# Transformer block with rotary attention and a ternary-weight gated feed-forward layer

A Trainium2 kernel in raw Bass for eight cores, and a series of changes to it. Each change is traced through the code, then its result is given.

The program records one instruction list per engine in `Rec` objects and replays them; order between engines comes only from tokens, pairs of a semaphore and a count, that `wait` turns into semaphore waits. The first phase normalizes the rows, projects V, then projects K and Q, where `rope_tail`, `square` and `norm` form a software pipeline over rotating `ro` and `sq` buffers. The attention phase walks block pairs of sixteen heads and interleaves output-projection groups from `fillq` with second layer-norm work from `vq`. The last projection window then runs while quantized activations are transposed into `xiT`. The feed-forward phase forms `h` in stripes, stores it in `d_h`, and reloads it with `q_load` for requantization and the down projection.

## The inputs

The reference program's inputs, by name, type and shape, before any split over the cores:

~~~text
L0_attn_x: float32 [4, 4096, 2048]
L0_attn_Wq: float32 [2048, 2048]
L0_attn_bq: float32 [2048]
L0_attn_Wk: float32 [2048, 2048]
L0_attn_bk: float32 [2048]
L0_attn_Wv: float32 [2048, 2048]
L0_attn_bv: float32 [2048]
L0_attn_Wo: float32 [2048, 2048]
L0_attn_bo: float32 [2048]
L0_ffn_w_gate: float32 [8192, 2048]
L0_ffn_w_up: float32 [8192, 2048]
L0_ffn_w_down: float32 [2048, 8192]
~~~

## The kernel

This version passes the check below. Parts that the changes do not touch are left out, as marked.

~~~python
import numpy as np
from contextlib import ExitStack
import concourse.bass as bass
import concourse.mybir as mybir
from concourse.bass_utils import run_bass_kernel_spmd
F32 = mybir.dt.float32
BF16 = mybir.dt.bfloat16
FP8 = mybir.dt.float8e4
I32 = mybir.dt.int32
AF = mybir.ActivationFunctionType
ALU = mybir.AluOpType
AX = mybir.AxisListType
D = 2048
S = 4096
NH = 16
DH = 128
DF = 8192
OWN = 2048
NIC = D // 128
NW_OWN = OWN // 512
NW_KV = S // 512
NKB = S // 128
TWO_PI = 2.0 * np.pi
CH = float(np.round(TWO_PI * 2 ** 11) * 2.0 ** -11)
CM = float(np.round((TWO_PI - CH) * 2 ** 25) * 2.0 ** -25)
CL = float(np.round((TWO_PI - CH - CM) * 2 ** 39) * 2.0 ** -39)
CR = float(np.float32(TWO_PI - CH - CM - CL))
IH = float(np.float32(1.0 / TWO_PI))
IL = float(np.float32(1.0 / TWO_PI - IH))
PH = float(np.float32(np.pi / 2))
PM2 = float(np.float32(np.pi / 2 - PH))
PL2 = float(np.float32(np.pi / 2 - PH - PM2))
PIM = float(np.nextafter(np.float32(np.pi), np.float32(0.0)))
MAGIC = float(3 * 2 ** 51)
RND = float(3 * 2 ** 22)
SCALE = float(np.float32(1.0 / np.sqrt(128.0)))
class _RInst:
    __slots__ = ("incs",)
    def __init__(self):
        self.incs = []
    def then_inc(self, sem, val=1):
        self.incs.append((sem, val))
        return self
class Rec:
    FUSE = ("tensor_tensor", "tensor_scalar", "scalar_tensor_tensor", "tensor_copy",
            "tensor_reduce", "reciprocal", "memset", "activation")
    def __init__(self, name):
        self.name = name
        self.ops = []
        self.seen = {}
    def _op(self, meth, *a, **k):
        inst = _RInst()
        self.ops.append((meth, a, k, inst))
        return inst
    def __getattr__(self, meth):
        if meth.startswith("_") or meth in ("name", "ops", "seen", "replay"):
            raise AttributeError(meth)
        return lambda *a, **k: self._op(meth, *a, **k)
# ... lines 59 to 78 left out
    def __init__(self, h, name):
        self.h = h
        self.name = name
        self.v = 0
    def inc(self, inst, n=1):
        inst.then_inc(self.h, n)
        self.v += n
        return self.v
def build_program(upto=99):
    nc = bass.Bass("TRN2", target_bir_lowering=False)
    d_xkv = nc.dram_tensor("xkv", [S, D], F32, kind="ExternalInput")
    d_WqT = nc.dram_tensor("WqT", [D, D], F32, kind="ExternalInput")
    d_WkT = nc.dram_tensor("WkT", [D, D], F32, kind="ExternalInput")
    d_WvT = nc.dram_tensor("WvT", [D, D], F32, kind="ExternalInput")
    d_WoT = nc.dram_tensor("WoT", [D, D], F32, kind="ExternalInput")
    d_bqT = nc.dram_tensor("bqT", [128, NH], F32, kind="ExternalInput")
    d_bkT = nc.dram_tensor("bkT", [128, NH], F32, kind="ExternalInput")
    d_bqS = nc.dram_tensor("bqS", [128, NH], F32, kind="ExternalInput")
    d_bkS = nc.dram_tensor("bkS", [128, NH], F32, kind="ExternalInput")
    d_bvb = nc.dram_tensor("bvb", [128, D], F32, kind="ExternalInput")
    d_bob = nc.dram_tensor("bob", [128, D], F32, kind="ExternalInput")
    d_wgT = nc.dram_tensor("wgT", [D, DF], F32, kind="ExternalInput")
    d_wuT = nc.dram_tensor("wuT", [D, DF], F32, kind="ExternalInput")
    d_wdT = nc.dram_tensor("wdT", [DF, D], F32, kind="ExternalInput")
    d_qpos = nc.dram_tensor("qpos", [1, OWN], F32, kind="ExternalInput")
    d_pos = nc.dram_tensor("pos", [1, NKB + 128], F32, kind="ExternalInput")
    d_kpos = nc.dram_tensor("kpos", [128, NKB], F32, kind="ExternalInput")
    d_jcol = nc.dram_tensor("jcol", [128, 1], F32, kind="ExternalInput")
    d_sgn = nc.dram_tensor("sgn", [128, 1], F32, kind="ExternalInput")
    d_ident = nc.dram_tensor("ident", [128, 128], F32, kind="ExternalInput")
    d_out = nc.dram_tensor("out", [OWN, D], F32, kind="ExternalOutput")
    d_xlnkv = nc.dram_tensor("xlnkv", [S, D], BF16)
    d_qT = nc.dram_tensor("qTd", [D, OWN], BF16)
    d_kT = nc.dram_tensor("kTd", [D, S], BF16)
    d_v = nc.dram_tensor("vd", [NH, 128, NKB, 128], BF16)
    d_x1 = nc.dram_tensor("x1d", [OWN, D], F32)
    d_xint = nc.dram_tensor("xintd", [OWN, D], BF16)
    d_h = nc.dram_tensor("hd", [NW_OWN, DF // 512, 128, 2048], F32)
    d_w0 = nc.dram_tensor("w0d", [16, 128, 1024], FP8)
    d_wdt = nc.dram_tensor("wdtd", [4, 8, 128, 4096], FP8)
    Y = Rec("sync")
    T = Rec("tensor")
    V = Rec("vector")
    Sc = Rec("scalar")
    G = Rec("gpsimd")
    RECS = [Y, T, V, Sc, G]
    st = ExitStack()
    sems = []
    def mksem(name):
        s = Sem(st.enter_context(nc.semaphore(name)), name)
        sems.append(s)
        return s
    sT = mksem("sT")
    sV = mksem("sV")
    sS = mksem("sS")
    sG = mksem("sG")
    dm = {n: mksem("d_" + n) for n in
          ["misc", "x0", "x1", "xt0", "xt1", "w0", "st0", "st1", "q0", "q1",
           "kv0", "kv1", "c0", "c1", "h0", "h1", "o0", "o1", "p0", "p1",
           "g0", "g1", "u0", "u1", "dd0", "dd1", "wr0", "wr1", "wr2", "tn0",
           "tn1", "wa0", "wa1", "wb0", "wb1", "gx0", "gx1", "gs0", "gs1", "gi",
           "W0", "W1", "W2", "xl0", "xl1", "xl2", "ls0", "ls1", "bv", "bv1", "bv2", "kv2", "kv3", "tw", "ts", "wg0", "wg1", "wg2", "wg3", "l0", "l1", "l2", "wd0", "wd1", "wd2", "wd3",
           "xi0", "xi1", "xi2", "xi3", "ob0", "ob1", "ob2", "ob3", "vs0", "vs1", "vs2", "vs3",
           "r0", "r1", "r2"] + [f"t{w}" for w in range(8)]}
    def wait(rec, *toks):
        for sem, val in toks:
            if val > rec.seen.get(sem.name, 0):
                rec.seen[sem.name] = val
                rec.wait_ge(sem.h, val)
    def barrier_all():
        for r in RECS:
            wait(r, *[(s, s.v) for s in sems])
    sb = lambda name, shape, dt: st.enter_context(nc.sbuf_tensor(name, shape, dt))
# ... lines 152 to 163 left out
    sbA = lambda name, shape, dt: pA.enter_context(nc.sbuf_tensor(name, shape, dt))
# ... lines 165 to 170 left out
    sb01 = lambda name, shape, dt: p01.enter_context(nc.sbuf_tensor(name, shape, dt))
# ... lines 172 to 183 left out
    big = [st.enter_context(nc.psum_tensor(f"big{i}", [128, 1024], F32)) for i in range(2)]
    pb = [big[i // 2][:, (i % 2) * 512:(i % 2 + 1) * 512] for i in range(4)]
    pb += [st.enter_context(nc.psum_tensor(f"pb{i}", [128, 512], F32))[:] for i in (4, 5)]
    prel = [(sT, 0)] * 8
    def vop(meth, *a, **k):
        wait(V, (sV, sV.v))
        return sV.inc(getattr(V, meth)(*a, **k))
    def sop(meth, *a, **k):
        wait(Sc, (sS, sS.v))
        return sS.inc(getattr(Sc, meth)(*a, **k))
    def gop(meth, *a, **k):
        wait(G, (sG, sG.v))
        return sG.inc(getattr(G, meth)(*a, **k))
    def top(meth, *a, **k):
        return sT.inc(getattr(T, meth)(*a, **k))
    gop("memset", g_ones_row[:], 1.0)
    gop("memset", g_ones_col[:], 1.0)
    gop("memset", g_onesb[:], 1.0)
    gop("memset", g_sel[:], 0.0)
    gop("memset", g_sel[:, 15:16], 1.0)
    gop("memset", g_Bd[:], 0.0)
    gop("memset", g_c10k[:], 10000.0)
    gop("memset", g_c127[:], 127.0)
    gop("memset", g_sxinv[:], 0.0)
    memtok = (sG, sG.v)
    def mean_of(mi, col, bank, free, tot):
        b_swn, b_tau, b_ntau = wstats[mi]
        wait(T, (sV, sV.v), free)
        top("matmul", bank[0:1, 0:1], col, g_ones_col[:], start=True, stop=True)
        wait(V, (sT, sT.v))
        vop("tensor_scalar", tot, bank[0:1, 0:1], 1.0 / (D * DF), 1e-5, ALU.mult, ALU.max)
        wait(T, (sV, sV.v))
        top("matmul", bank[:, 0:1], g_ones_row[:], tot, start=True, stop=True)
        wait(V, (sT, sT.v))
        vop("tensor_scalar", b_swn[:], bank[:, 0:1], -1.0, None, ALU.mult)
        vop("tensor_scalar", b_tau[:], bank[:, 0:1], 0.5, None, ALU.mult)
        vop("tensor_scalar", b_ntau[:], bank[:, 0:1], -0.5, None, ALU.mult)
    kvR = att[:, 0:18432]
    qTb = [att[:, 18432 + i * 512:18944 + i * 512] for i in range(3)]
    Eb = [att[:, 19968 + i * 1024:20992 + i * 1024] for i in range(4)]
    ctxT0 = att[:, 24064:32256]
    hsem = [dm["kv0"], dm["kv1"], dm["xt0"], dm["kv2"], dm["kv3"]]
    heads = [(t, h) for t in range(NW_OWN) for h in range(NH)]
    htok = {}
    hdone = {}
    LAST3 = 3 * NH - 1
    def kv_of(n):
        if n <= LAST3:
            b = (n % 3) * 6144
            return kvR[:, b:b + 3072], kvR[:, b + 3072:b + 6144], n % 3
        b = ((n - LAST3 - 1) % 2) * 8192
        return kvR[:, b:b + 4096], kvR[:, b + 4096:b + 8192], 3 + (n - LAST3 - 1) % 2
    def load_head(n):
# ... lines 237 to 248 left out
        W = 1024 * (t + 1)
# ... lines 250 to 255 left out
    with ExitStack() as p1:
        sb1 = lambda name, shape, dt: p1.enter_context(nc.sbuf_tensor(name, shape, dt))
        banks = pb + [p1.enter_context(nc.psum_tensor(f"p1b{i}", [128, 512], F32))[:]
# ... lines 259 to 276 left out
        NEARLY = 28
        xslot = [b % 3 if b < NEARLY else b % 2 for b in range(NKB)]
        lslot = [b % 2 if b < NEARLY else 0 for b in range(NKB)]
        def x_load(b):
            xsem[xslot[b]].inc(Sc.dma_start(xb[xslot[b]], d_xkv.ap()[b * 128:(b + 1) * 128, :]),
                               16)
        def x_load_after(b):
            later = [c for c in range(b + 1, NKB) if xslot[c] == xslot[b]]
            if later:
                x_load(later[0])
# ... lines 287 to 294 left out
        def bv_load(g, *frees):
            wait(Y, *frees)
            bvsem[g].inc(Y.dma_start(bvbuf[g], d_bvb.ap()[:, g * 512:(g + 1) * 512]), 16)
            return (bvsem[g], bvsem[g].v)
# ... lines 299 to 302 left out
        KQ = [(k, g) for k in ("k", "q") for g in range(8)]
        WV = [W0f, W1f, W2f, W1f]
        WSRC = {"v": d_WvT, "k": d_WkT, "q": d_WqT}
# ... lines 306 to 311 left out
        def W_load(u, *frees):
            wait(G, *frees)
            cw = 512 if u[0] == "v" else 256
            for part in range(4):
                src = WSRC[u[0]].ap()[part * 512:(part + 1) * 512,
                                      u[1] * cw:(u[1] + 1) * cw].rearrange(
                    "(c p) o -> p c o", p=128)
                dst = wbuf[u][:, part * 4 * cw:(part + 1) * 4 * cw].rearrange(
                    "p (c o) -> p c o", c=4)
                wsm[u].inc(G.dma_start(dst, src), 16)
            wtok[u] = (wsm[u], wsm[u].v)
# ... lines 323 to 343 left out
        def ln_stats(b):
            sl = xslot[b]
            st3 = lnS[:, (b % 3) * 32:(b % 3 + 1) * 32]
            wait(V, (xsem[sl], xsem[sl].v))
            for i in range(4):
                sV.inc(V.bn_stats(st3[:, i * 6:(i + 1) * 6], xb[sl][:, i * 512:(i + 1) * 512]))
            vop("bn_aggr", st3[:, 24:26], st3[:, 0:24])
            vop("tensor_scalar", st3[:, 26:27], st3[:, 25:26], 1e-5, None, ALU.add)
            wait(Sc, (sV, sV.v))
            sop("activation", st3[:, 27:28], st3[:, 26:27], AF.Ln)
            sop("activation", st3[:, 28:29], st3[:, 27:28], AF.Exp, bias=0.0, scale=-0.5)
            return (sS, sS.v)
        def ln_norm(b, rtok):
            sl = xslot[b]
            so = lslot[b]
            st3 = lnS[:, (b % 3) * 32:(b % 3 + 1) * 32]
            wait(V, rtok)
            vop("scalar_tensor_tensor", st3[:, 29:30], st3[:, 24:25], -1.0, st3[:, 28:29],
                ALU.mult, ALU.mult)
# ... lines 363 to 402 left out
        def v_unit(b, g):
# ... lines 404 to 418 left out
            if vfree[e]:
                wait(V, vfree[e])
            sV.inc(V.tensor_tensor(vo[e], banks[bk], bvbuf[g], ALU.add))
            bankfree[bk] = (sV, sV.v)
# ... lines 423 to 458 left out
        def wa_load():
            k = wi[0]
            if k >= len(items):
                return
            wi[0] += 1
            sl = k % 2
            wait(Y, wfree[sl])
            wsem[sl].inc(Y.dma_start(wat[sl], items[k][1]), 16)
            wpend.append((k, (wsem[sl], wsem[sl].v)))
        def wa_reduce():
# ... lines 469 to 473 left out
            if sl == 0:
                wait(V, tok, *([wcoltok[0]] if j == 0 and k else []))
                sV.inc(V.tensor_reduce(wcol[:, j // 2:j // 2 + 1], wat[sl], AX.X, ALU.add,
                                       apply_absolute_value=True))
                wfree[sl] = (sV, sV.v)
            else:
                wait(Sc, tok, *([wcoltok[0]] if j == 1 and k > 1 else []))
                sS.inc(Sc.activation(wat[sl], wat[sl], AF.Abs,
                                     accum_out=wcol[:, 32 + j // 2:33 + j // 2]))
# ... lines 483 to 489 left out
        def wa_step():
            wa_reduce()
# ... lines 492 to 501 left out
        NT = NKB + 128
        def tables():
# ... lines 504 to 511 left out
            nbank[0] += 1
            wait(T, tok, bankfree[bk], postok)
            top("matmul", banks[bk][:, 0:1], g_ones_row[:], tsm[0:1, 1:2], start=True, stop=True)
            top("matmul", banks[bk][:, 128:128 + NT], g_ones_row[:], posr, start=True,
# ... lines 516 to 565 left out
        def table_block(b, which):
            sinP, cosP = ttab[:, NKB:NT], ttab[:, NT + NKB:2 * NT]
            tab, c0 = (Ctab, 0) if which == 0 else (Stab, 64)
            out = tab[:, b * 128:(b + 1) * 128]
            vop("tensor_scalar", out, cosP, tbase[:, c0 + b:c0 + b + 1], None, ALU.mult)
            vop("scalar_tensor_tensor", out, sinP, tbase[:, c0 + 32 + b:c0 + 33 + b], out,
                ALU.mult, ALU.add)
# ... lines 573 to 603 left out
        vop("tensor_copy", identf, g_ident[:])
        nmtok = (sV, sV.v)
        pN = banks[7]
        pNfree = [(sV, sV.v)]
        qsfree = [(sV, sV.v)] * 2
        rofree = [[(sV, sV.v)]] * 3
        sqfree = [(sV, sV.v)] * 3
        rsem = [dm["r0"], dm["r1"], dm["r2"]]
        ropeq = []
        sqq = []
        normq = []
        wait(Sc, vend)
        def rope_tail():
            i, kind, h, w, nw, qtok, bk = ropeq.pop(0)
            e, e3 = i % 2, i % 3
            bT, bs = (g_bkT, g_bkS) if kind == "k" else (g_bqT, g_bqS)
            c0 = w * 512 if kind == "k" else w * 1024
            wait(V, qtok)
            sV.inc(V.scalar_tensor_tensor(t1[e], banks[bk], bT[:, h:h + 1],
                                          Ctab[:, c0:c0 + 512], ALU.add, ALU.mult))
            bankfree[bk] = (sV, sV.v)
            vop("scalar_tensor_tensor", t2, qs[e], bs[:, h:h + 1], Stab[:, c0:c0 + 512],
                ALU.add, ALU.mult)
            qsfree[e] = (sV, sV.v)
            wait(V, *rofree[e3])
            vop("tensor_tensor", ro[e3], t1[e], t2, ALU.add)
            rtok = (sV, sV.v)
            wait(Y, rtok)
            dst = d_kT if kind == "k" else d_qT
            rsem[e3].inc(Y.dma_start(
                dst.ap()[h * 128:(h + 1) * 128, w * 512:(w + 1) * 512], ro[e3]), 16)
            sqq.append((i, kind, h, w, nw, rtok, (rsem[e3], rsem[e3].v)))
        def square():
            i, kind, h, w, nw, rtok, dtok = sqq.pop(0)
            e3 = i % 3
            wait(Sc, rtok, sqfree[e3])
            sS.inc(Sc.activation(sq[e3], ro[e3], AF.Square))
            rofree[e3] = [dtok, (sS, sS.v)]
            normq.append((i, kind, h, w, nw, (sS, sS.v)))
        def norm():
            i, kind, h, w, nw, stok = normq.pop(0)
            e3 = i % 3
            wait(T, stok)
            if w == 0:
                wait(T, pNfree[0])
            top("matmul", pN, g_sel[:, 15 - w:143 - w], sq[e3],
                start=(w == 0), stop=(w == nw - 1))
            sqfree[e3] = (sT, sT.v)
            if w == nw - 1:
                wait(V, (sT, sT.v))
                nm = nmk if kind == "k" else nmq
                vop("tensor_reduce", nm[0:16, h:h + 1], pN[0:16, :], AX.X, ALU.max)
                pNfree[0] = (sV, sV.v)
        i = 0
# ... lines 658 to 660 left out
        for gi, u in enumerate(KQ):
# ... lines 662 to 672 left out
            for hh in range(2):
                h = g * 2 + hh
                for w in range(nw):
# ... lines 676 to 684 left out
                    sT.inc(m)
                    mtok = (sT, sT.v)
                    e = i % 2
                    wait(Sc, mtok, qsfree[e])
                    sS.inc(Sc.activation(qs[e][0:64, :], banks[bk][64:128, :], AF.Identity))
                    sS.inc(Sc.activation(qs[e][64:128, :], banks[bk][0:64, :], AF.Identity))
                    qtok = (sS, sS.v)
                    ropeq.append((i, kind, h, w, nw, qtok, bk))
                    if len(ropeq) > 1:
                        rope_tail()
                    if len(sqq) > 1:
                        square()
                    if len(normq) > 1:
                        norm()
                    wa_step()
                    i += 1
            wlast[gi] = (sT, sT.v)
        while ropeq:
            rope_tail()
        while sqq:
            square()
        while normq:
            norm()
        while wpend:
            wa_reduce()
        wait(T, (sV, sV.v), *[bankfree[b] for b in (3, 4)])
# ... lines 711 to 731 left out
    NTB = OWN // 128
    with ExitStack() as p2:
        p2l = ExitStack()
        p2r = ExitStack()
        sb2 = lambda name, shape, dt: p2l.enter_context(nc.sbuf_tensor(name, shape, dt))
        sb3 = lambda name, shape, dt: p2r.enter_context(
            nc.sbuf_tensor(name, shape, dt, side="right"))
        sbk = lambda name, shape, dt: p2.enter_context(
            nc.sbuf_tensor(name, shape, dt, side="right"))
        pb67 = [st.enter_context(nc.psum_tensor(f"p2b{i}", [128, 512], F32)) for i in (6, 7)]
# ... lines 742 to 754 left out
        NEB = 4
        LAG = 3
# ... lines 757 to 762 left out
        def wo_load(parts):
            for _ in range(parts):
                if wopart[0] < 16:
                    part = wopart[0]
                    wopart[0] += 1
                    wsem.inc(G.dma_start(Wosb[:, part * D:(part + 1) * D],
                                         d_WoT.ap()[part * 128:(part + 1) * 128, :]), 16)
        dm["misc"].inc(Y.dma_start(g_bob[:], d_bob.ap()), 16)
        bobtok = (dm["misc"], dm["misc"].v)
        def pairs_of(t):
            diag = [(8 * t + j, 8 * t + 4 + j, j * 128) for j in range(4)]
            full = [(2 * i, 2 * i + 1, None) for i in range(4 * t)]
            return [p for i in range(4) for p in (diag[i:i + 1] + full[i:i + 1])] + full[4:]
# ... lines 776 to 780 left out
        ctxdone = {}
        wofree = {}
        xsem = [dm["gx0"], dm["gx1"]]
        x1sem = [dm["gs0"], dm["gs1"]]
        xisem = dm["gi"]
        xrfree = [(sV, 0), (sV, 0)]
        x1free = [[], []]
        xifree = []
        xistored = {}
        xrtok = {}
        vq = []
        def xr_load(tb):
            if tb >= NTB:
                return
            sl = tb % 2
            r = ((tb // 4) * 8 + tb % 4) * 128
            wait(G, xrfree[sl])
            xsem[sl].inc(G.dma_start(xres[sl][:], d_xkv.ap()[r:r + 128, :]), 16)
            tok = (xsem[sl], xsem[sl].v)
            def add_bo():
                wait(V, tok, bobtok)
                xrtok[tb] = (sV, vop("tensor_tensor", xres[sl][:], xres[sl][:], g_bob[:],
                                     ALU.add))
            return add_bo
        def ln2(tb):
            sl = tb % 2
            x1 = x1b[sl]
            mx, mn, a, b, s6, s7 = [c[:] for c in cw]
            mean = bag[sl][:, 0:1]
            var = bag[sl][:, 1:2]
            def store_x1():
                wait(G, (sV, sV.v))
                x1sem[sl].inc(G.dma_start(d_x1.ap()[tb * 128:(tb + 1) * 128, :], x1[:]), 16)
            def stats(i):
                def f():
                    if i == 0:
                        store_x1()
                    vop("bn_stats", bst[:, i * 6:(i + 1) * 6], x1[:, i * 512:(i + 1) * 512])
                return f
            def aggr():
                vop("bn_aggr", bag[sl][:], bst[:])
                vop("tensor_scalar", rs[sl][:], var, 1e-5, None, ALU.add)
                wait(Sc, (sV, sV.v))
                sop("activation", rs[sl][:], rs[sl][:], AF.Ln)
                sop("activation", rs[sl][:], rs[sl][:], AF.Exp, bias=0.0, scale=-0.5)
            def fmax():
                vop("tensor_reduce", mx, x1[:], AX.X, ALU.max)
            def fmin():
                vop("tensor_reduce", mn, x1[:], AX.X, ALU.min)
            def cols():
                vop("tensor_tensor", a, mx, mean, ALU.subtract)
                vop("tensor_tensor", b, mean, mn, ALU.subtract)
                vop("tensor_tensor", a, a, b, ALU.max)
                wait(V, (sS, sS.v))
                vop("tensor_tensor", a, a, rs[sl][:], ALU.mult)
                vop("tensor_scalar", a, a, 1e-5, None, ALU.max)
                vop("tensor_scalar", g_sxinv[:, tb:tb + 1], a, g_rec127[:], None, ALU.mult)
                vop("reciprocal", b, g_sxinv[:, tb:tb + 1])
                vop("tensor_tensor", s6, rs[sl][:], b, ALU.mult)
                vop("tensor_tensor", s7, mean, s6, ALU.mult)
                vop("tensor_scalar", s7, s7, -1.0, None, ALU.mult)
            def scale():
                wait(V, (x1sem[sl], x1sem[sl].v))
                vop("tensor_scalar", x1[:], x1[:], s6, s7, ALU.mult, ALU.add)
            def rnd():
                wait(V, *xifree)
                vop("tensor_scalar", xib[:], x1[:], RND, -RND, ALU.add, ALU.add)
                x1free[sl] = [(sV, sV.v)]
                wait(G, (sV, sV.v))
                xisem.inc(G.dma_start(d_xint.ap()[tb * 128:(tb + 1) * 128, :], xib[:]), 16)
                xifree[:] = [(xisem, xisem.v)]
                xistored[tb] = (xisem, xisem.v)
            return [stats(0), stats(1), stats(2), stats(3), aggr, fmax, fmin, cols, scale, rnd]
        def wo_group(w, g, bank):
            tbl, dmc = g // 4, g % 4
            tb = w * 4 + tbl
            def mm(c):
                def f():
                    if c == NH - 1:
                        wait(T, ctxdone[(w, NH - 1)])
                    if c == 0:
                        wait(T, (wsem, wsem.v), ctxdone[(w, NH - 2)])
                        if bank in wofree:
                            wait(T, wofree[bank])
                    m = T.matmul(WOB[bank],
                                 ctxT[w % 2][:, c * 512 + tbl * 128:c * 512 + (tbl + 1) * 128],
                                 Wosb[:, c * D + dmc * 512:c * D + (dmc + 1) * 512],
                                 start=(c == 0), stop=(c == NH - 1))
                    if c == NH - 1:
                        sT.inc(m)
                        if g == 15:
                            ctxTfree[w % 2] = (sT, sT.v)
                        evac()
                return f
            def evac():
                if tb not in xrtok:
                    pend.pop(tb)()
                wait(V, (sT, sT.v), xrtok[tb], *(x1free[tb % 2] if dmc == 0 else []))
                vop("tensor_tensor", x1b[tb % 2][:, dmc * 512:(dmc + 1) * 512], WOB[bank],
                    xres[tb % 2][:, dmc * 512:(dmc + 1) * 512], ALU.add)
                wofree[bank] = (sV, sV.v)
                if dmc == 3:
                    xrfree[tb % 2] = (sV, sV.v)
                    vq.extend(ln2(tb))
                    nxt = xr_load(tb + 2)
                    if nxt:
                        pend[tb + 2] = nxt
            return [mm(c) for c in range(NH)]
        WOB = {0: psum_o[:], 1: pb[0], 2: pb[1], 3: pb[2], 4: pb[3]}
        pend = {0: xr_load(0), 1: xr_load(1)}
        fillq = []
        ngrp = [0]
        def groups_at(t, h):
            if t == 1:
                return 0 if h < 4 else 1 + (h % 3 == 0)
            return 0 if h == 0 else 1 + (h == NH - 1)
        steps = []
        for n, (t, h) in enumerate(heads):
            pl = pairs_of(t)
            for i, pr in enumerate(pl):
                steps.append((n, t, h, i, len(pl), pr))
        done = []
        epi = []
# ... lines 904 to 928 left out
        def epilogue():
            n, t, h, tok = epi.pop(0)
            r = rinv
            wait(Sc, tok)
            wait(Sc, ctxfree[(n + 1) % 2])
            sop("activation", r[:], psum_s[:], AF.Identity)
# ... lines 935 to 951 left out
        def tern0(j, step):
# ... lines 953 to 961 left out
            elif step == 1:
                wait(V, (dm["tw"], dm["tw"].v))
                vop("tensor_scalar", twp[:], twf[:], tau[:], None, ALU.is_gt)
            else:
# ... lines 966 to 973 left out
        for g in range(len(steps) + LAG):
            if g < len(steps):
# ... lines 976 to 987 left out
                if i == 0:
                    wait(T, htok[n])
                lo = c0 or 0
                for half, kk in enumerate((ka, kb)):
# ... lines 992 to 1004 left out
                if c0 is not None:
# ... lines 1006 to 1009 left out
                    etok = (sV, sV.v)
                done.append(etok)
                for _ in range(fillrate):
                    if fillq:
                        fillq.pop(0)()
            if g >= LAG:
                consume(g - LAG)
            if epi:
                epilogue()
            if g < 96 and g % 6 == 5:
                wait(G, (sS, sS.v))
                wo_load(1)
            if g in (8, 16):
                mi = g // 8 - 1
                vop("tensor_tensor", g_wtot[:, 2 * mi:2 * mi + 1], g_wtot[:, 2 * mi:2 * mi + 1],
                    g_wtot[:, 2 * mi + 1:2 * mi + 2], ALU.add)
                mean_of(mi, g_wtot[:, 2 * mi:2 * mi + 1], psum_o, (sV, sV.v),
                        g_wtot[0:1, 4 + mi:5 + mi])
                wofree[0] = (sV, sV.v)
            if vq and (g >= len(steps) or steps[g][5][2] is None):
                vq.pop(0)()
        wofree.update({b: scfree[0] for b in (1, 2)})
        wofree.update({b: scfree[1] for b in (3, 4)})
        attn = [(s, s.v) for s in (sT, sS, sV)] + [tstok[0]]
        p2l.close()
        pA.close()
        NFW = DF // 512
        NTOK = OWN // 128
        pbx = pb + [p[:] for p in pb67]
        p4 = st.enter_context(ExitStack())
        sb4 = lambda name, shape, dt: p4.enter_context(nc.sbuf_tensor(name, shape, dt))
# ... lines 1041 to 1047 left out
        sbf = lambda name, shape, dt: p4f.enter_context(nc.sbuf_tensor(name, shape, dt))
        wg0 = sbf("p4_wg0", [128, 2 * NIC * 512], FP8)
        wgt, wut = [wg0[:, 0:8192]], [wg0[:, 8192:16384]]
        xiT = [sbf(f"p4_xiT{w}", [128, NIC * 512], BF16) for w in range(2)]
        Cg = sbf("p4_Cg", [128, OWN], F32)
        for e in (Y, G, V, Sc):
            wait(e, *attn)
        for j in range(16):
            ob = (wgt, wut)[j % 2][0]
            dm["dd1"].inc(Y.dma_start(ob[:, (j // 2) * 1024:(j // 2 + 1) * 1024], d_w0.ap()[j]),
                          16)
        w0tok = (dm["dd1"], dm["dd1"].v)
        gop("memset", ones128[:], 1.0)
        gop("memset", hacc[:], 0.0)
        hacctok = (sG, sG.v)
        vop("tensor_copy", identf[:], g_ident[:])
        xts = [dm["xt1"], dm["h0"], dm["x0"], dm["x1"]]
        xtok = {}
        def xi_load(w):
            wait(Y, xistored[4 * w + 3])
            for ic in range(NIC):
                xts[w].inc(Y.dma_start(
                    xiT[w][:, ic * 512:(ic + 1) * 512],
                    d_xint.ap()[w * 512:(w + 1) * 512, ic * 128:(ic + 1) * 128],
                    transpose=True), 16)
            xtok[w] = (xts[w], xts[w].v)
        def row_prep(col):
            for b in range(4):
                vop("tensor_scalar", diag[b][:], identf[:], col[:, b:b + 1], None, ALU.mult)
            return (sV, sV.v)
        def row_mm(bank, *free):
            wait(T, hacctok, *free)
            for b in range(4):
                m = T.matmul(pbx[bank][:, b * 128:(b + 1) * 128], ones128[:], diag[b][:],
                             start=True, stop=True)
            sT.inc(m)
        def gate_row(w, bank):
            wait(V, (sT, sT.v))
            vop("tensor_copy", Cg[:, w * 512:(w + 1) * 512], pbx[bank][:])
        def gate_cols(w):
            c = slice(w * 4, w * 4 + 4)
            vop("tensor_scalar", colg[:, c], g_sxinv[:, c], swn_g[:], None, ALU.mult)
            vop("tensor_scalar", colu[:, c], g_sxinv[:, c], swn_u[:], None, ALU.mult)
            return row_prep(colg[:, c])
        rowfree = [ctxfree[0], ctxfree[1]]
        xi_load(0)
        xi_load(1)
        for g in range(16):
            if g % 4 == 0 and g < 12:
                dtok = gate_cols(g // 4)
            for f in wo_group(3, g, g % 5):
                f()
            if g % 4 == 2 and g < 12:
                row_mm(4 + (g // 4) % 2, dtok, rowfree[(g // 4) % 2])
            if g % 4 == 3 and g < 12:
                gate_row(g // 4, 4 + (g // 4) % 2)
                rowfree[(g // 4) % 2] = (sV, sV.v)
            for _ in range(3):
                if vq:
                    vq.pop(0)()
        wodone = [(sT, sT.v), (sV, sV.v), (sS, sS.v)] + [(xs, xs.v) for xs in xsem]
        p2r.close()
        sbr = lambda name, shape, dt: p2r.enter_context(
            nc.sbuf_tensor(name, shape, dt, side="right"))
        if True:
# ... lines 1113 to 1131 left out
            def w_load(src, k):
                sl = k % 3
                if wlfree[sl]:
                    wait(Y, wlfree[sl])
                wlsem[sl].inc(Y.dma_start(wfb[sl][:].rearrange("p (c o) -> p c o", c=src.shape[1])
                                          if len(src.shape) == 3 else wfb[sl][:], src), 16)
                return (wlsem[sl], wlsem[sl].v)
            def tern_a(k, ltok, tau):
                wait(V, ltok, (sV, sV.v))
                vop("tensor_scalar", wpb[:], wfb[k % 3][:], tau[:], None, ALU.is_gt)
            def tern_b(k, out, ntau, free):
                if free:
                    wait(V, free)
                vop("scalar_tensor_tensor", out, wfb[k % 3][:], ntau[:], wpb[:],
                    ALU.is_lt, ALU.subtract, saturate=False)
                wlfree[k % 3] = (sV, sV.v)
            def stripe_jobs(fw):
                slf = fw % 2
                jobs = []
                for grp in range(4):
                    for wT, ob, tau, ntau in [(d_wgT, wgt[slf], tau_g, ntau_g),
                                              (d_wuT, wut[slf], tau_u, ntau_u)]:
                        src = wT.ap()[grp * 512:(grp + 1) * 512,
                                      fw * 512:(fw + 1) * 512].rearrange(
                            "(c p) o -> p c o", p=128)
                        jobs.append((src, ob[:, grp * 2048:(grp + 1) * 2048], tau, ntau,
                                     None))
                return jobs
            def down_jobs(fw):
                jobs = []
                for ti in range((fw - 7) * 8, (fw - 6) * 8) if 7 <= fw < 15 else ():
                    jobs.append((d_wdT.ap()[ti * 128:(ti + 1) * 128, :], wdb[ti % 2][:],
                                 tau_d, ntau_d, ti))
                return jobs
# ... lines 1166 to 1174 left out
            def mean_load():
                k = wmn[0]
                if k < DF // 128:
                    wmn[0] += 1
                    if wmfree[k % 2]:
                        wait(G, wmfree[k % 2])
                    wmsem[k % 2].inc(G.dma_start(wmb[k % 2][:],
                                                 d_wdT.ap()[k * 128:(k + 1) * 128, :]), 16)
                    wmq.append((k, (wmsem[k % 2], wmsem[k % 2].v)))
            def mean_sum():
                if wmq:
                    k, tok = wmq.pop(0)
                    wait(Sc, tok)
                    sS.inc(Sc.activation(wmb[k % 2][:], wmb[k % 2][:], AF.Abs,
                                         accum_out=wmcol[:, k:k + 1]))
                    wmfree[k % 2] = (sS, sS.v)
                    mean_load()
            def mean_down(bank, free):
                wait(V, wmfree[0], wmfree[1])
                vop("tensor_reduce", wmean[:, 0:1], wmcol[:], AX.X, ALU.add)
                wait(T, (sV, sV.v), free)
                top("matmul", pbx[bank][:, 0:1], ones128[:], wmean[:, 0:1], start=True,
                    stop=True)
# ... lines 1198 to 1205 left out
            def feed_load():
                if queue:
                    k = job[0]
                    job[0] += 1
                    j = queue.pop(0)
                    loaded.append((k, j, w_load(j[0], k)))
            stripefree = [None, None]
            def tern_first():
                k, (src, out, tau, ntau, ti), ltok = loaded[0]
                tern_a(k, ltok, tau)
            def tern_second(fw):
                k, (src, out, tau, ntau, ti), ltok = loaded.pop(0)
                free = wdfree[ti % 2] if ti is not None else stripefree[fw % 2]
# ... lines 1219 to 1228 left out
                return vt
            bankfree = {0: wofree[1], 1: wofree[2], 2: wofree[3], 3: wofree[4],
                        4: rowfree[0], 5: rowfree[1], 6: sumfree[0], 7: wofree[0]}
            sttok = {}
            sttok[0] = w0tok
            last15 = []
            w3 = 0
            mean_load()
            mean_load()
            tgfree = [None, None]
            hsem = [dm["g0"], dm["h1"], dm["dd0"]]
            hfree = [[], [], []]
            abfree = [None, None]
            late = []
            accfree = [hacctok] * NW_OWN
            n = [0]
            def row_max():
                e, w, tok = late.pop(0)
                ha = hacc[:, w * 512:(w + 1) * 512]
                wait(V, tok, accfree[w])
                sV.inc(V.tensor_tensor(ha, ha, abb[e][:], ALU.max))
                abfree[e] = accfree[w] = (sV, sV.v)
            hqt = [x[:] for x in xiT] + [wm[:].bitcast(BF16), wg1[:].bitcast(BF16)]
# ... lines 1252 to 1257 left out
            QG = [(w, g) for w in range(NW_OWN) for g in range(16)]
            ql = []
            nq = [0]
            def hq_of(w, g):
                return hqt[(w * 4 + g // 4) % 6][:, (g % 4) * 2048:(g % 4 + 1) * 2048]
            def q_load():
                k = len(ql)
                if k < len(QG):
                    sl = k % 3
                    if lfree[sl]:
                        wait(G, lfree[sl])
                    wait(G, *htoks[QG[k]])
                    lsem[sl].inc(G.dma_start(wfb[sl][:], d_h.ap()[QG[k][0], QG[k][1]]), 16)
                    ql.append((lsem[sl], lsem[sl].v))
            def q_do(*frees):
# ... lines 1273 to 1282 left out
                lfree[sl] = qtok[(w, g)] = (sV, sV.v)
            def h_max(w, bank, free):
                c = slice(w * 4, w * 4 + 4)
                wait(T, accfree[w], free)
                for b in range(4):
                    tr = T.transpose(pbx[bank][:, b * 128:(b + 1) * 128],
# ... lines 1289 to 1302 left out
                return row_prep(hf[:, c]), btok
            def h_row(w, bank, dtok, free):
                row_mm(bank, dtok, free)
                wait(V, (sT, sT.v))
                vop("tensor_copy", Fb[:, w * 512:(w + 1) * 512], pbx[bank][:])
                return (sV, sV.v)
# ... lines 1309 to 1313 left out
            def wd_load():
                k = len(wl)
                if k < len(wq):
                    w, dmc, c = wq[k]
                    sl = k % 4
                    if wdfree2[sl]:
                        wait(Y, wdfree2[sl])
                    wdsem[sl].inc(Y.dma_start(wds[sl], d_wdt.ap()[dmc, c]), 16)
                    wl.append((wdsem[sl], wdsem[sl].v))
            for fw in range(NFW):
# ... lines 1324 to 1332 left out
                if True:
                    for u, (fs, w) in enumerate(units):
# ... lines 1335 to 1366 left out
                        bg, bu = i % 4, 4 + i % 4
                        wait(T, xtok[w], sttok[fw], bankfree[bg])
                        for ic in range(NIC):
                            mm = T.matmul(pbx[bg][:],
# ... lines 1371 to 1393 left out
                        if late:
                            row_max()
                        if loaded and (fw > 0 or i >= 4):
                            tern_first()
                        h = hb[i % 3]
                        wait(V, stok, utok)
                        wait(V, *hfree[i % 3])
                        sV.inc(V.tensor_tensor(h[:], pbx[bu][:], sgb[e][:], ALU.mult))
                        bankfree[bu] = htok = (sV, sV.v)
                        hs = hsem[i % 3]
                        wait(Y, htok)
                        hs.inc(Y.dma_start(d_h.ap()[w, fw, :, fs * 512:(fs + 1) * 512],
                                           h[:]), 16)
                        wait(Sc, htok, *(abfree[e:e + 1] if i > 1 else []))
                        sS.inc(Sc.activation(abb[e][:], h[:], AF.Abs))
                        htoks.setdefault((w, fw), []).append((hs, hs.v))
                        hfree[i % 3] = [(hs, hs.v), (sS, sS.v)]
                        if fw == NFW - 1 and u >= 8:
                            q_do(last15[(u - 8) // 4])
                            q_load()
                        if fw == NFW - 1 and u % 4 == 3:
                            last15.append(utok)
                        late.append((e, w, (sS, sS.v)))
                        if i >= 12 and i % 3 != 2:
# ... lines 1418 to 1432 left out
            bfree = bankfree
            wait(Sc, *x1free[0], *x1free[1], *[(s, s.v) for s in x1sem])
            for g in range(8, 16):
                q_do(last15[g // 4])
# ... lines 1437 to 1502 left out
def _finalize(nc, st, RECS):
    with nc.Block() as block:
        block.sync(lambda e: RECS[0].replay(e))
        block.tensor(lambda e: RECS[1].replay(e))
        block.vector(lambda e: RECS[2].replay(e))
        block.scalar(lambda e: RECS[3].replay(e))
        block.gpsimd(lambda e: RECS[4].replay(e))
    st.close()
    return nc
def build(upto=99):
    nc, st, RECS = build_program(upto)
    return _finalize(nc, st, RECS)
def own_index(par):
    return np.concatenate([np.arange(128 * g, 128 * (g + 1)) for g in range(par, NKB, 2)])
def kv_index(par):
    blocks = []
    for t in range(NW_OWN):
        for q in (par, 1 - par):
            blocks += [8 * t + 2 * j + q for j in range(4)]
    return np.concatenate([np.arange(128 * g, 128 * (g + 1)) for g in blocks])
def host_inputs(inputs):
# ... lines 1524 to 1551 left out
    jcol = np.tile(np.arange(64, dtype=np.float32), 2).reshape(128, 1)
# ... lines 1553 to 1569 left out
def kernel(**inputs):
    in_maps = host_inputs(inputs)
    nc = build()
    res = run_bass_kernel_spmd(nc, in_maps, core_ids=list(range(8)))
    out = np.empty((4, S, D), np.float32)
    for c in range(8):
        b, par = c // 2, c % 2
        out[b, own_index(par)] = np.asarray(res.results[c]["out"])
    return out
~~~

## The check

Each version is built for the chip and then run in the instruction-level simulator with its race detector on. The run must end, and the outputs must be finite and agree with the reference within bounds. A version can fail by a data race (a PSUM bank conflict among them), a semaphore race, a deadlock, NaN or inf, wrong values, a read of memory that it has not written, or a refusal by the build. The simulator fills memory that was never written with NaN and refuses most reads of bytes that still belong to an earlier tile.

## Change 1, to the kernel above

~~~diff
--- before.py
+++ after.py
@@ -607,7 +607,8 @@
         pNfree = [(sV, sV.v)]
         qsfree = [(sV, sV.v)] * 2
         rofree = [[(sV, sV.v)]] * 3
-        sqfree = [(sV, sV.v)] * 3
+        sq.append(vo[0])
+        sqfree = [(sV, sV.v)] * 3 + [vfree[0]]
         rsem = [dm["r0"], dm["r1"], dm["r2"]]
         ropeq = []
         sqq = []
@@ -635,9 +636,9 @@
             sqq.append((i, kind, h, w, nw, rtok, (rsem[e3], rsem[e3].v)))
         def square():
             i, kind, h, w, nw, rtok, dtok = sqq.pop(0)
-            e3 = i % 3
-            wait(Sc, rtok, sqfree[e3])
-            sS.inc(Sc.activation(sq[e3], ro[e3], AF.Square))
+            e3, e4 = i % 3, i % 4
+            wait(Sc, rtok, sqfree[e4])
+            sS.inc(Sc.activation(sq[e4], ro[e3], AF.Square))
             rofree[e3] = [dtok, (sS, sS.v)]
             normq.append((i, kind, h, w, nw, (sS, sS.v)))
         def norm():
~~~

The change adds `vo[0]` as a fourth `sq` buffer with `vfree[0]` as its release token, and has `square()` pick its `sq` and `sqfree` entry by `i % 4`. Two things are to be checked: whether `norm()` reads and releases the same `sq` slot that `square()` filled for that `i`, and whether `vo[0]` has no other user from `vfree[0]` until the last `norm()`.

At iteration `i` of the K/Q loop the calls run in the order `rope_tail`, `square`, `norm`, and the length tests make them handle passes `i-1`, `i-2` and `i-3`. `square()` now fills `sq[e4]`, while `norm()` still computes `e3 = i % 3`, reads `sq[e3]` and sets `sqfree[e3]`. For passes 0 to 2 the indices agree. Pass 3 is squared into `sq[3]`, but its `norm()` reads `sq[0]`.

Iteration 6 records `square()` for pass 4, a write of `sq[0]`, before `norm()` for pass 3, a read of `sq[0]`. That write waits on `sqfree[0]`, still the token of pass 0. The scalar engine's `mtok` wait reaches only the projection of pass 6, which precedes this `norm()` on the tensor queue. The `norm()` waits only on its own `stok`. Read and write of `sq[0]` are unordered.

The write to `vo[0]` waits on `vfree[0]`, as `v_unit` does before rewriting `vo[e]`. No `norm()` ever reads `vo[0]`, so the sums are also wrong; that second fault could show only when outputs are compared, after the race.

Verdict: it fails with a data race.

Result: the version failed with a data race.

~~~text
RaceCondition: Single-core race (core 0)
WRITE(p1_W1) without proper synchronization with prior op READ(p1_W1) which is PE instruction #2680, but this WRITE is only synchronized with PE instructions through #2679.
Prior Instruction I-5816 :  PE Matmult out=[dt.float32@p1b7_set:[[512, 128], [1, 512]]] in=[dt.bfloat16@p1_W1_set+6656:[[8192, 128], [1, 512]], dt.bfloat16@g_sel_set+12:[[143, 128], [1, 128]]] start_tensor_calc=False stop_tensor_calc=False tile_size=(128, 128) tile_position=(0, 0)  update:S[sT]++1
Current Instruction I-34140 : ACT Activation wait:S[sV]>=605 out=[dt.bfloat16@p1_W1_set+6656:[[8192, 128], [1, 512]]] in=[dt.bfloat16@p1_W1_set+5632:[[8192, 128], [1, 512]], 0, 1, 0] func=ActivationFunctionType.Square  update:S[sS]++1
~~~

## Change 2, to the kernel above

This one passes the check and is taken as given; a later change starts from it.

~~~diff
--- before.py
+++ after.py
@@ -885,11 +885,13 @@
                     nxt = xr_load(tb + 2)
                     if nxt:
                         pend[tb + 2] = nxt
+                        vq.append(nxt)
             return [mm(c) for c in range(NH)]
         WOB = {0: psum_o[:], 1: pb[0], 2: pb[1], 3: pb[2], 4: pb[3]}
         pend = {0: xr_load(0), 1: xr_load(1)}
         fillq = []
         ngrp = [0]
+        MEAN0 = 66
         def groups_at(t, h):
             if t == 1:
                 return 0 if h < 4 else 1 + (h % 3 == 0)
@@ -1019,13 +1021,27 @@
             if g < 96 and g % 6 == 5:
                 wait(G, (sS, sS.v))
                 wo_load(1)
-            if g in (8, 16):
-                mi = g // 8 - 1
-                vop("tensor_tensor", g_wtot[:, 2 * mi:2 * mi + 1], g_wtot[:, 2 * mi:2 * mi + 1],
-                    g_wtot[:, 2 * mi + 1:2 * mi + 2], ALU.add)
-                mean_of(mi, g_wtot[:, 2 * mi:2 * mi + 1], psum_o, (sV, sV.v),
-                        g_wtot[0:1, 4 + mi:5 + mi])
-                wofree[0] = (sV, sV.v)
+            if MEAN0 <= g < MEAN0 + 16:
+                mi, hop = (g - MEAN0) // 8, (g - MEAN0) % 8
+                col = g_wtot[:, 2 * mi:2 * mi + 1]
+                tot = g_wtot[0:1, 4 + mi:5 + mi]
+                if hop == 0:
+                    vop("tensor_tensor", col, col, g_wtot[:, 2 * mi + 1:2 * mi + 2], ALU.add)
+                    mtok = (sV, sV.v)
+                elif hop == 3:
+                    wait(T, mtok)
+                    top("matmul", psum_o[0:1, 0:1], col, g_ones_col[:], start=True, stop=True)
+                    wait(V, (sT, sT.v))
+                    vop("tensor_scalar", tot, psum_o[0:1, 0:1], 1.0 / (D * DF), 1e-5, ALU.mult,
+                        ALU.max)
+                    mtok = (sV, sV.v)
+                elif hop == 6:
+                    wait(T, mtok)
+                    top("matmul", psum_o[:, 0:1], g_ones_row[:], tot, start=True, stop=True)
+                    wait(V, (sT, sT.v))
+                    for t_s, f in zip(wstats[mi], (-1.0, 0.5, -0.5)):
+                        vop("tensor_scalar", t_s[:], psum_o[:, 0:1], f, None, ALU.mult)
+                    wofree[0] = (sV, sV.v)
             if vq and (g >= len(steps) or steps[g][5][2] is None):
                 vq.pop(0)()
         wofree.update({b: scfree[0] for b in (1, 2)})
@@ -1054,9 +1070,9 @@
             wait(e, *attn)
         for j in range(16):
             ob = (wgt, wut)[j % 2][0]
-            dm["dd1"].inc(Y.dma_start(ob[:, (j // 2) * 1024:(j // 2 + 1) * 1024], d_w0.ap()[j]),
+            dm["wg2"].inc(G.dma_start(ob[:, (j // 2) * 1024:(j // 2 + 1) * 1024], d_w0.ap()[j]),
                           16)
-        w0tok = (dm["dd1"], dm["dd1"].v)
+        w0tok = (dm["wg2"], dm["wg2"].v)
         gop("memset", ones128[:], 1.0)
         gop("memset", hacc[:], 0.0)
         hacctok = (sG, sG.v)
~~~

## Change 3, on top of change 2

~~~diff
--- before.py
+++ after.py
@@ -137,7 +137,7 @@
            "kv0", "kv1", "c0", "c1", "h0", "h1", "o0", "o1", "p0", "p1",
            "g0", "g1", "u0", "u1", "dd0", "dd1", "wr0", "wr1", "wr2", "tn0",
            "tn1", "wa0", "wa1", "wb0", "wb1", "gx0", "gx1", "gs0", "gs1", "gi",
-           "W0", "W1", "W2", "xl0", "xl1", "xl2", "ls0", "ls1", "bv", "bv1", "bv2", "kv2", "kv3", "tw", "ts", "wg0", "wg1", "wg2", "wg3", "l0", "l1", "l2", "wd0", "wd1", "wd2", "wd3",
+           "W0", "W1", "W2", "xl0", "xl1", "xl2", "ls0", "ls1", "bv", "bv1", "bv2", "kv2", "kv3", "tw", "ts", "wg0", "wg1", "wg2", "wg3", "l0", "l1", "l2", "hs0", "hs1", "hs2", "wd0", "wd1", "wd2", "wd3",
            "xi0", "xi1", "xi2", "xi3", "ob0", "ob1", "ob2", "ob3", "vs0", "vs1", "vs2", "vs3",
            "r0", "r1", "r2"] + [f"t{w}" for w in range(8)]}
     def wait(rec, *toks):
@@ -206,18 +206,6 @@
     gop("memset", g_c127[:], 127.0)
     gop("memset", g_sxinv[:], 0.0)
     memtok = (sG, sG.v)
-    def mean_of(mi, col, bank, free, tot):
-        b_swn, b_tau, b_ntau = wstats[mi]
-        wait(T, (sV, sV.v), free)
-        top("matmul", bank[0:1, 0:1], col, g_ones_col[:], start=True, stop=True)
-        wait(V, (sT, sT.v))
-        vop("tensor_scalar", tot, bank[0:1, 0:1], 1.0 / (D * DF), 1e-5, ALU.mult, ALU.max)
-        wait(T, (sV, sV.v))
-        top("matmul", bank[:, 0:1], g_ones_row[:], tot, start=True, stop=True)
-        wait(V, (sT, sT.v))
-        vop("tensor_scalar", b_swn[:], bank[:, 0:1], -1.0, None, ALU.mult)
-        vop("tensor_scalar", b_tau[:], bank[:, 0:1], 0.5, None, ALU.mult)
-        vop("tensor_scalar", b_ntau[:], bank[:, 0:1], -0.5, None, ALU.mult)
     kvR = att[:, 0:18432]
     qTb = [att[:, 18432 + i * 512:18944 + i * 512] for i in range(3)]
     Eb = [att[:, 19968 + i * 1024:20992 + i * 1024] for i in range(4)]
@@ -787,6 +775,7 @@
         x1free = [[], []]
         xifree = []
         xistored = {}
+        lndone = []
         xrtok = {}
         vq = []
         def xr_load(tb):
@@ -798,9 +787,10 @@
             xsem[sl].inc(G.dma_start(xres[sl][:], d_xkv.ap()[r:r + 128, :]), 16)
             tok = (xsem[sl], xsem[sl].v)
             def add_bo():
-                wait(V, tok, bobtok)
-                xrtok[tb] = (sV, vop("tensor_tensor", xres[sl][:], xres[sl][:], g_bob[:],
-                                     ALU.add))
+                if tb not in xrtok:
+                    wait(G, tok, bobtok)
+                    xrtok[tb] = (sG, gop("tensor_tensor", xres[sl][:], xres[sl][:], g_bob[:],
+                                         ALU.add))
             return add_bo
         def ln2(tb):
             sl = tb % 2
@@ -840,17 +830,22 @@
                 vop("tensor_tensor", s7, mean, s6, ALU.mult)
                 vop("tensor_scalar", s7, s7, -1.0, None, ALU.mult)
             def scale():
-                wait(V, (x1sem[sl], x1sem[sl].v))
-                vop("tensor_scalar", x1[:], x1[:], s6, s7, ALU.mult, ALU.add)
+                if tb < 12:
+                    wait(V, (x1sem[sl], x1sem[sl].v))
+                    vop("tensor_scalar", x1[:], x1[:], s6, s7, ALU.mult, ALU.add)
+                else:
+                    wait(Sc, (x1sem[sl], x1sem[sl].v), (sV, sV.v))
+                    sop("activation", x1[:], x1[:], AF.Identity, bias=s7, scale=s6)
             def rnd():
-                wait(V, *xifree)
+                wait(V, *xifree, *([(sS, sS.v)] if tb >= 12 else []))
                 vop("tensor_scalar", xib[:], x1[:], RND, -RND, ALU.add, ALU.add)
                 x1free[sl] = [(sV, sV.v)]
                 wait(G, (sV, sV.v))
                 xisem.inc(G.dma_start(d_xint.ap()[tb * 128:(tb + 1) * 128, :], xib[:]), 16)
                 xifree[:] = [(xisem, xisem.v)]
                 xistored[tb] = (xisem, xisem.v)
-            return [stats(0), stats(1), stats(2), stats(3), aggr, fmax, fmin, cols, scale, rnd]
+            return [stats(0), stats(1), stats(2), stats(3), aggr, fmax, fmin, cols, scale, rnd,
+                    lambda: lndone.append(tb)]
         def wo_group(w, g, bank):
             tbl, dmc = g // 4, g % 4
             tb = w * 4 + tbl
@@ -873,6 +868,8 @@
                         evac()
                 return f
             def evac():
+                while dmc == 0 and tb >= 2 and tb - 2 not in lndone:
+                    vq.pop(0)()
                 if tb not in xrtok:
                     pend.pop(tb)()
                 wait(V, (sT, sT.v), xrtok[tb], *(x1free[tb % 2] if dmc == 0 else []))
@@ -1070,9 +1067,9 @@
             wait(e, *attn)
         for j in range(16):
             ob = (wgt, wut)[j % 2][0]
-            dm["wg2"].inc(G.dma_start(ob[:, (j // 2) * 1024:(j // 2 + 1) * 1024], d_w0.ap()[j]),
+            dm["dd1"].inc(Y.dma_start(ob[:, (j // 2) * 1024:(j // 2 + 1) * 1024], d_w0.ap()[j]),
                           16)
-        w0tok = (dm["wg2"], dm["wg2"].v)
+        w0tok = (dm["dd1"], dm["dd1"].v)
         gop("memset", ones128[:], 1.0)
         gop("memset", hacc[:], 0.0)
         hacctok = (sG, sG.v)
@@ -1252,7 +1249,7 @@
             mean_load()
             mean_load()
             tgfree = [None, None]
-            hsem = [dm["g0"], dm["h1"], dm["dd0"]]
+            hsem = [dm["hs0"], dm["hs1"], dm["hs2"]]
             hfree = [[], [], []]
             abfree = [None, None]
             late = []
@@ -1417,8 +1414,8 @@
                         sV.inc(V.tensor_tensor(h[:], pbx[bu][:], sgb[e][:], ALU.mult))
                         bankfree[bu] = htok = (sV, sV.v)
                         hs = hsem[i % 3]
-                        wait(Y, htok)
-                        hs.inc(Y.dma_start(d_h.ap()[w, fw, :, fs * 512:(fs + 1) * 512],
+                        wait(G, htok)
+                        hs.inc(G.dma_start(d_h.ap()[w, fw, :, fs * 512:(fs + 1) * 512],
                                            h[:]), 16)
                         wait(Sc, htok, *(abfree[e:e + 1] if i > 1 else []))
                         sS.inc(Sc.activation(abb[e][:], h[:], AF.Abs))
~~~

The change moves `add_bo` and the `d_h` stores to gpsimd, late `scale` work to the scalar engine and `d_w0` loads to `Y`, adds `lndone` and `hs0`–`hs2`, and deletes `mean_of`. Two things are to be checked: whether `evac` reuses `x1b` and reads `xres` only after `ln2(tb - 2)` and one `add_bo`, and whether `hfree` and `htoks` cover every `d_h` store.

`ln2` now returns ten work entries followed by `lambda: lndone.append(tb)`. They enter `vq` at the `dmc == 3` `evac` of a block, so those of `tb - 2` are queued before `tb` starts. At `dmc == 0` the `while` pops `vq` until `tb - 2` is in `lndone`; `rnd` has then set `x1free[tb % 2]` before the wait reads it. Where `tb - 2 >= 12`, that `rnd` waited on `sS`, so the scalar-engine `scale` is included. `add_bo` works only if `tb not in xrtok`, and `evac` uses the same test, so one holder issues the add. `evac` waits on `xrtok[tb]`, now an `sG` count, before reading `xres`.

Each `d_h` store waits on `htok` and adds 16 to `hsem[i % 3]`. Its token goes into `htoks[(w, fw)]` and, with the `sS` count of the `Abs`, into `hfree[i % 3]`. Pass `i + 3` waits on both before rewriting the buffer, so each semaphore has one store in flight and its count is exact. `q_load` waits on every token in `htoks[QG[k]]`.

Verdict: it passes the check.

Result: the version passed the check.

## Change 4, on top of change 3

~~~diff
--- before.py
+++ after.py
@@ -682,7 +682,7 @@
                         rope_tail()
                     if len(sqq) > 1:
                         square()
-                    if len(normq) > 1:
+                    if len(normq) > 2:
                         norm()
                     wa_step()
                     i += 1
@@ -1067,9 +1067,9 @@
             wait(e, *attn)
         for j in range(16):
             ob = (wgt, wut)[j % 2][0]
-            dm["dd1"].inc(Y.dma_start(ob[:, (j // 2) * 1024:(j // 2 + 1) * 1024], d_w0.ap()[j]),
+            dm["wg2"].inc(G.dma_start(ob[:, (j // 2) * 1024:(j // 2 + 1) * 1024], d_w0.ap()[j]),
                           16)
-        w0tok = (dm["dd1"], dm["dd1"].v)
+        w0tok = (dm["wg2"], dm["wg2"].v)
         gop("memset", ones128[:], 1.0)
         gop("memset", hacc[:], 0.0)
         hacctok = (sG, sG.v)
~~~

The change lets `normq` hold one more entry before `norm()` runs in the K/Q loop, and issues the `d_w0` loads from gpsimd on `wg2`. Two things are to be checked: whether every `square()`, in the loop and in the closing drain, writes an `sq` slot whose previous contents `norm()` has already read, and whether `w0tok` on `wg2` is reached only when all sixteen loads have landed.

With the new test, iteration `i` runs `square()` for pass `i-2` and `norm()` for pass `i-4`. The slot written, `(i-2) % 3`, last held pass `i-5`, whose `norm()` was recorded in iteration `i-1`, so inside the loop `sqfree[e3]` names the right matmul. K has 4096/512 = 8 windows for each of 16 heads and Q has 4, which makes 192 passes. After pass 191, `normq` holds 188 and 189, `sqq` holds 190 and `ropeq` holds 191.

The drain empties `ropeq`, then all of `sqq`, and only then `normq`. Square 190 writes slot 1, whose pass 187 was read by the `norm()` of iteration 191. Square 191 writes slot 2, which still holds pass 188. `sqfree[2]` is the token of pass 185, so nothing orders this scalar write against the tensor engine's read for pass 188.

At the second place, sixteen loads of 16 raise `wg2` by 256, `w0tok` is taken after the loop, and gpsimd waited on `attn` first. That place holds; the write of `sq[2]` does not.

Verdict: it fails with a data race.

Result: the version failed with a data race.

~~~text
RaceCondition: Single-core race (core 0)
WRITE(p1_W1) without proper synchronization with prior op READ(p1_W1) which is PE instruction #5825, but this WRITE is only synchronized with PE instructions through #5824.
Prior Instruction I-8737 :  PE Matmult out=[dt.float32@p1b7_set:[[512, 128], [1, 512]]] in=[dt.bfloat16@p1_W1_set+7680:[[8192, 128], [1, 512]], dt.bfloat16@g_sel_set+15:[[143, 128], [1, 128]]] start_tensor_calc=True stop_tensor_calc=False tile_size=(128, 128) tile_position=(0, 0)  update:S[sT]++1
Current Instruction I-34549 : ACT Activation wait:S[sV]>=1293 out=[dt.bfloat16@p1_W1_set+7680:[[8192, 128], [1, 512]]] in=[dt.bfloat16@p1_W1_set+6144:[[8192, 128], [1, 512]], 0, 1, 0] func=ActivationFunctionType.Square  update:S[sS]++1
~~~

## Change 5, on top of change 3

~~~diff
--- before.py
+++ after.py
@@ -595,7 +595,8 @@
         pNfree = [(sV, sV.v)]
         qsfree = [(sV, sV.v)] * 2
         rofree = [[(sV, sV.v)]] * 3
-        sqfree = [(sV, sV.v)] * 3
+        sq.append(vo[0])
+        sqfree = [(sV, sV.v)] * 3 + [vfree[0]]
         rsem = [dm["r0"], dm["r1"], dm["r2"]]
         ropeq = []
         sqq = []
@@ -623,20 +624,20 @@
             sqq.append((i, kind, h, w, nw, rtok, (rsem[e3], rsem[e3].v)))
         def square():
             i, kind, h, w, nw, rtok, dtok = sqq.pop(0)
-            e3 = i % 3
-            wait(Sc, rtok, sqfree[e3])
-            sS.inc(Sc.activation(sq[e3], ro[e3], AF.Square))
+            e3, e4 = i % 3, i % 4
+            wait(Sc, rtok, sqfree[e4])
+            sS.inc(Sc.activation(sq[e4], ro[e3], AF.Square))
             rofree[e3] = [dtok, (sS, sS.v)]
             normq.append((i, kind, h, w, nw, (sS, sS.v)))
         def norm():
             i, kind, h, w, nw, stok = normq.pop(0)
-            e3 = i % 3
+            e4 = i % 4
             wait(T, stok)
             if w == 0:
                 wait(T, pNfree[0])
-            top("matmul", pN, g_sel[:, 15 - w:143 - w], sq[e3],
+            top("matmul", pN, g_sel[:, 15 - w:143 - w], sq[e4],
                 start=(w == 0), stop=(w == nw - 1))
-            sqfree[e3] = (sT, sT.v)
+            sqfree[e4] = (sT, sT.v)
             if w == nw - 1:
                 wait(V, (sT, sT.v))
                 nm = nmk if kind == "k" else nmq
@@ -682,7 +683,7 @@
                         rope_tail()
                     if len(sqq) > 1:
                         square()
-                    if len(normq) > 1:
+                    if len(normq) > 2:
                         norm()
                     wa_step()
                     i += 1
@@ -1067,9 +1068,9 @@
             wait(e, *attn)
         for j in range(16):
             ob = (wgt, wut)[j % 2][0]
-            dm["dd1"].inc(Y.dma_start(ob[:, (j // 2) * 1024:(j // 2 + 1) * 1024], d_w0.ap()[j]),
+            dm["wg2"].inc(G.dma_start(ob[:, (j // 2) * 1024:(j // 2 + 1) * 1024], d_w0.ap()[j]),
                           16)
-        w0tok = (dm["dd1"], dm["dd1"].v)
+        w0tok = (dm["wg2"], dm["wg2"].v)
         gop("memset", ones128[:], 1.0)
         gop("memset", hacc[:], 0.0)
         hacctok = (sG, sG.v)
~~~

The change makes `vo[0]` a fourth `sq` slot indexed by `i % 4`, delays `norm()` by one entry, and issues the `d_w0` loads from gpsimd on `wg2`. Two things are to be checked: whether every `sq` slot, `vo[0]` included, is free when `square()` writes it, through the closing drain, and whether the `wg2` loads follow the last use of `wg0`'s bytes and `w0tok` counts them all.

Iteration `i` runs `square()` for pass `i-2` and `norm()` for pass `i-4`. The slot written, `(i-2) % 4`, last held pass `i-6`, whose `norm()` was recorded in iteration `i-2`. `norm()` uses `e4` for its read and for `sqfree[e4]`, so the wait in `square()` names the matmul that read the slot. K gives 16 × 8 passes and Q 16 × 4, so the last pass is 191 and the drain starts with `norm()` done through 187. Squares 190 and 191 write slots 2 and 3, last held by 186 and 187. Passes 188 to 191 then occupy one slot each. The first write to `vo[0]`, pass 3, waits on `vfree[0]`, the token `v_unit` waits on before overwriting `vo[e]`.

`wg0` is allocated after `p2l.close()` and `pA.close()`. Gpsimd waits on `attn`, the current `sT`, `sS` and `sV` counts plus `tstok[0]`, before the first load. Sixteen loads add 256 to `wg2`, `w0tok` is taken after the last, and `wait(T, xtok[w], sttok[fw], bankfree[bg])` applies it through `sttok[0]`.

Verdict: it passes the check.

Result: the version passed the check.

## Change 6, on top of change 3

~~~diff
--- before.py
+++ after.py
@@ -1076,10 +1076,10 @@
         vop("tensor_copy", identf[:], g_ident[:])
         xts = [dm["xt1"], dm["h0"], dm["x0"], dm["x1"]]
         xtok = {}
-        def xi_load(w):
-            wait(Y, xistored[4 * w + 3])
-            for ic in range(NIC):
-                xts[w].inc(Y.dma_start(
+        def xi_load(w, q=Y, part=range(NIC)):
+            wait(q, xistored[4 * w + 3])
+            for ic in part:
+                xts[w].inc(q.dma_start(
                     xiT[w][:, ic * 512:(ic + 1) * 512],
                     d_xint.ap()[w * 512:(w + 1) * 512, ic * 128:(ic + 1) * 128],
                     transpose=True), 16)
@@ -1104,12 +1104,12 @@
             return row_prep(colg[:, c])
         rowfree = [ctxfree[0], ctxfree[1]]
         xi_load(0)
-        xi_load(1)
         for g in range(16):
             if g % 4 == 0 and g < 12:
                 dtok = gate_cols(g // 4)
             for f in wo_group(3, g, g % 5):
                 f()
+            xi_load(1, Sc, [g])
             if g % 4 == 2 and g < 12:
                 row_mm(4 + (g // 4) % 2, dtok, rowfree[(g // 4) % 2])
             if g % 4 == 3 and g < 12:
~~~

The change parametrizes `xi_load` by queue and blocks, and issues the transposes for `xiT[1]` from the scalar queue, one after each `wo_group(3, g, g % 5)`. Two things are to be checked: whether the transposes issued from `Sc` are never in flight together with those issued from `Y`, and whether the `xtok[1]` used by the matmuls covers all sixteen blocks of `xiT[1]`.

`xi_load(0)` issues sixteen transposes from `Y` on `xts[0]`, after a wait on `xistored[3]`. `xi_load(1, Sc, [g])` issues one per trip from `Sc` on `xts[1]`, and its only wait is `wait(q, xistored[4 * w + 3])`, the store of block 7. In this stretch no printed wait of `Sc` names `xts[0]`, and none of `Y` names `xts[1]`. The `sV` waits that `Sc` takes inside `ln2` follow work on `x1`, which reads neither half of `xiT`.

The two queues can therefore have transposes in flight together, whichever issues first. The Trainium skill, "DMA: Bandwidth & Descriptors", says that two such streams can silently corrupt both destinations, and that only the earlier stream's full completion count, here 256 for either set, separates them. The hazard is one of the chip itself.

At the second place, sixteen calls with `g` from 0 to 15 cover each block once, and the last call leaves `xtok[1]` at the full 256. The count is complete, but it does not vouch for the rows, so the kernel breaks at the unordered transposes.

Verdict: it fails with a data race.

Result: the version failed with a data race.

~~~text
RaceCondition: Serialization hazard (transpose DMA then transpose DMA): the earlier instruction completes at semaphore $118 >= 80 and engine SP has only waited for $118 >= 0 when the current instruction issues; two descriptor streams (different issuing engines or SWDGE queues) may have crossbar transposes in flight at the same time. On trn2 both complete with status ok while whole source rows can land in the wrong columns of both destinations. Make that engine wait for the value the earlier instruction completes at, its full completion count: a smaller count, or waiting only until the earlier instruction has issued, is not enough.
Earlier instruction:
[cut]
~~~
